# A change to a kernel

A Trainium2 kernel in raw Bass. Each change is traced through the code before it is run; then its result is given, and at the end why.

## The inputs

From the reference program:

~~~python
kernel_name = 'mk_xattn_ffn_d2_seqx_r8_d917f8'
~~~

The reference program's inputs, by name, type and shape:

~~~text
x: float32 [32, 128, 128]
ctx_1024: float32 [32, 77, 128]
mask_SxS2_bk1: bool [128, 77]
mask_BxS2_bf0: bool [32, 77]
L0_xattn_Wq: float32 [128, 128]
L0_xattn_bq: float32 [128]
L0_xattn_Wk: float32 [128, 128]
L0_xattn_bk: float32 [128]
L0_xattn_Wv: float32 [128, 128]
L0_xattn_bv: float32 [128]
L0_xattn_Wo: float32 [128, 128]
L0_xattn_bo: float32 [128]
L0_ffn_Wg: float32 [8, 128]
L0_ffn_W1: float32 [8, 128, 512]
L0_ffn_W2: float32 [8, 512, 128]
L1_xattn_q_w: float32 [128, 128]
L1_xattn_q_b: float32 [128]
L1_xattn_k_w: float32 [128, 128]
L1_xattn_k_b: float32 [128]
L1_xattn_v_w: float32 [128, 128]
L1_xattn_v_b: float32 [128]
L1_xattn_o_w: float32 [128, 128]
L1_xattn_o_b: float32 [128]
L1_ffn_gate_w: float32 [8, 128]
L1_ffn_gate_b: float32 [8]
L1_ffn_w1: float32 [8, 128, 176]
L1_ffn_b1: float32 [8, 176]
L1_ffn_w3: float32 [8, 128, 176]
L1_ffn_b3: float32 [8, 176]
L1_ffn_w2: float32 [8, 176, 128]
L1_ffn_b2: float32 [8, 128]
L1_ffn_sw1: float32 [128, 176]
L1_ffn_sb1: float32 [176]
L1_ffn_sw3: float32 [128, 176]
L1_ffn_sb3: float32 [176]
L1_ffn_sw2: float32 [176, 128]
L1_ffn_sb2: float32 [128]
~~~

## The kernel

This version passes the check below. Parts that the changes do not touch are left out, as marked.

~~~python
from contextlib import ExitStack
import numpy as np
import concourse.bass as bass
from concourse import mybir
F32 = mybir.dt.float32
BF16 = mybir.dt.bfloat16
U8 = mybir.dt.uint8
U32 = mybir.dt.uint32
ALU = mybir.AluOpType
ACT = mybir.ActivationFunctionType
AX = mybir.AxisListType
B, T, D = 32, 128, 128
TK = 77
H, DH = 16, 8
G, J = 4, 4
# ... lines 16 to 23 left out
E = E0
N = B * T
NBP = 128
NB = 2 * D
SLOTS = 2 * N // 128 + E - 1
PAST = SLOTS - 2 * N // 128
REGION = N + 128
SHARED = E * REGION + PAST * 128
RW = 132
X0, IDX, WGT = 1, D + 1, D + 2
# ... lines 34 to 36 left out
C_HALF, C_EPS, C_BEFORE, C_SLOT, C_FIRST = 472, 476, 480, 616, 688
C_V1, C_V2 = 704, 720
C_END = 728
NR = 3
CTAIL = J * TK - 256
CROWS = 2 * CTAIL
# ... lines 43 to 45 left out
def shape_constants():
# ... lines 47 to 52 left out
    half = DH // 2
# ... lines 54 to 60 left out
    for g in range(G):
        odd = g % 2
        for part in range(2):
            heads = (CHUNK_AT[odd][part] - GK * odd + p) // TK
            half = part ^ odd
            for slot in range(2):
                c[:, C_V1 + (4 * part + g) * 2 + slot] = heads == 2 * half + slot
        c[:, C_V2 + g] = heads == 1 + odd
        c[:, C_V2 + G + g] = (p >= CTAIL * odd) & (p < CTAIL * odd + CTAIL)
    c[:, C_SLOT:C_SLOT + SLOTS] = np.arange(SLOTS)
    c[:, C_FIRST:C_FIRST + E] = np.arange(E) * REGION
    return c
# ... lines 73 to 79 stand in the diff
KEYS_AT = ((), (10, 14, 18, 22, 26, 28, 30))
CHOOSE_AT = ((9, 13, 17, 19), (11, 15, 19, 23, 27, 29, 31))
LATE_AT = ((22, 24, 26, 28, 30), ())
RANK_AT = ((10, 14, 18, 20, 23, 25, 27, 29, 31, 33, 35), (12, 16, 20, 24, 28, 30, 32, 34, 36))
KB = 6
KCH = -(-B // KB)
# ... lines 86 to 92 stand in the diff
FRONT_AT = {"divide": (("v", 0, 1),), "turn last but one": (("v", 1, 2),), "products last but one": (("k", 0, 2),),
            "turn last": (("v", 2, 3),), "products last": (("v", 3, 5),), "rank last": (("k", 2, KCH), ("v", 5, VCH))}
COPIES_AT = {"turn last but one": (("v", 0, 1),), "products last but one": (("v", 1, 2), ("k", 0, 1)), "normalise last": (("k", 1, 2),),
             "turn last": (("v", 2, 3),), "products last": (("v", 3, 4),), "choose last": (("v", 4, 5),),
             "rank last": (("k", 2, KCH), ("v", 5, VCH))}
# ... lines 98 to 100 left out
def group_of(groups, n):
    return [g for g, (b0, size, _, _) in enumerate(groups) if b0 <= n < b0 + size][0]
def ring_slot(groups, n):
    b0, _, at, _ = groups[group_of(groups, n)]
    return at + n - b0
def tenant_before(groups, g):
    _, size, at, _ = groups[g]
# ... lines 108 to 111 left out
def lane(groups, g):
    return groups[g][3]
def in_lane(groups, g):
    return sum(size for i, (_, size, _, at) in enumerate(groups) if at == lane(groups, g) and i <= g)
# ... lines 116 to 128 left out
        for g, (b0, size, _, _) in enumerate(GROUPS_AT[layer]):
# ... lines 130 to 142 left out
class Steps:
    def __init__(self, sem):
        self.sem, self.n = sem, 0
    def mark(self, ins):
        self.n += 1
        ins.then_inc(self.sem, 1)
    def wait(self, eng):
        eng.wait_ge(self.sem, self.n)
    def then(self, eng, ins):
        self.mark(ins)
        self.wait(eng)
def attention(nc, st, layer, w):
    rope = layer == 1
    groups = GROUPS_AT[layer]
    START = -6 if rope else -4
    ctx, sh = st["ctx"], st["shared"]
    def sb(name, shape, dt=F32):
        return ctx.enter_context(nc.sbuf_tensor(f"{name}_{layer}", shape, dt))
    def sem(name):
        return ctx.enter_context(nc.semaphore(f"{name}_{layer}"))
    x, cst, identb = st["x"], st["cst"], st["identb"]
# ... lines 164 to 181 left out
    pos, carry, posk, posf, posi = sh["pos"], sh["carry"], sh["posk"], sh["posf"], sh["posi"]
# ... lines 183 to 224 left out
    products_taken = sem("products_taken")
# ... lines 226 to 235 left out
    dve_step = sem("dve_step")
# ... lines 237 to 242 left out
    scattered = st["scattered"][layer]
# ... lines 244 to 252 left out
    maps_done = sem("maps_done")
    n_const = 16 * (4 if rope else 5)
    rows = w["rows"]
# ... lines 256 to 259 left out
    def wait(eng, s, value):
        if value > 0:
            eng.wait_ge(s, value)
    def row(n):
        return x[:, n, :]
    def fill_up(eng, experts):
        eng.wait_ge(st["maps_ready"], layer + 1)
        for e in experts:
            count = 128 * (1 if e < E - 1 else 1 + PAST)
            first = nc.s_assert_within(eng.value_load(st["fill"][0:1, e:e + 1]), 0, (e + 1) * REGION - 128,
                                       skip_runtime_bounds_check_because="a region has room for all the tokens")
            eng.dma_start(rows[bass.ds(first, count), :], st["filling"][e * 128:e * 128 + count, :]).then_inc(filled, 16)
# ... lines 272 to 278 left out
    def sync(sp):
        def load_results(j):
            wait(sp, x_taken, j - 1)
# ... lines 282 to 287 left out
        else:
# ... lines 289 to 294 left out
            for at, (b0, b1) in enumerate(((2, 8), (8, B))):
                sp.dma_start(x[:, b0:b1, :], st["x_dram"][:, b0:b1, :]).then_inc(st["x_in"][1 + at], 16)
# ... lines 297 to 315 left out
    def shared_turned(eng, n):
        eng.wait_ge(rows_turned, turns_of(n))
    def rows_scattered(eng):
        for g in last_of_lanes(groups):
            eng.wait_ge(scattered[lane(groups, g)], 32 * in_lane(groups, g))
# ... lines 321 to 330 stand in the diff
        sp.dma_start(ctxT[:, 0:2 * KB * TK], st["ctxT_dram"][:, 0:2 * KB * TK]).then_inc(ctx_in[0], 16)
    def early_loads(sp):
        sp.dma_start(W[:, :, :], w["W"]).then_inc(consts_in, 16)
        sp.dma_start(cols[:, :], w["cols"]).then_inc(consts_in, 16)
        sp.dma_start(bv[:, :], w["bv"].partition_broadcast(128)).then_inc(consts_in, 16)
        sp.dma_start(gb[:, :], w["gb"].partition_broadcast(128)).then_inc(consts_in, 16)
    def gpsimd(pool):
        steps = Steps(pool_step)
        zero = st["zero"]
        if not rope:
            nc.gpsimd.memset(mv[:, :, :, :], 1.0).then_inc(mv_set, 1)
            steps.then(pool, nc.gpsimd.memset(vm[:, :, :, :], 0.0))
            steps.then(pool, nc.gpsimd.memset(raw[:, 2 * G:3 * G, :, :], 0.0))
# ... lines 344 to 355 left out
        if rope:
            nc.gpsimd.tensor_copy(bandb[:, :], cst[:, C_BAND:C_BAND + TK]).then_inc(masks_set, 1)
        def norms(k):
            t = (k + 4) // 2
            pool.wait_ge(mv_ready, t + 1)
            wait(pool, rstd_ready, t)
# ... lines 362 to 365 left out
            nc.gpsimd.tensor_tensor(nmr[:, t % 2, :], negm[:, :], rstd[:, t % 2, :], ALU.mult).then_inc(rstd_ready, 1)
        def keys(n):
            pool.wait_ge(k_turned, n // KB + 1)
            wait(pool, s_ready, n - 1)
# ... lines 370 to 373 left out
            nc.gpsimd.tensor_tensor(
                kexp[:, n % 2, :, :], kT[:, n * TK:(n + 1) * TK].unsqueeze(1).broadcast_to([128, J, TK]),
                cst[:, C_HM:C_HM + J].unsqueeze(2).broadcast_to([128, J, TK]), ALU.mult).then_inc(kexp_ready, 1)
        def padded_values(n):
            values_moved(pool, n)
            wait(pool, pv_done, n - 1)
            own = vm[:, n % 2, :, :]
# ... lines 381 to 384 left out
            nc.gpsimd.tensor_tensor(
                slots_of_lasts(n % 2)[:, :, :, 0:DH], raw[:, 4:12, n, :].rearrange("p (c q) d -> p c q d", q=2),
                in_last.unsqueeze(3).broadcast_to([128, 4, 2, DH]),
                ALU.mult).then_inc(vm_ready, 1)
        def take_results(j):
            pool.wait_ge(results_in[j % 2], 32 * (j // 2) + 32)
            wait(pool, x_taken, j)
            y = [yc[:, j % 2, k, :, :] for k in range(2)]
            steps.then(pool, nc.gpsimd.tensor_tensor(y[0], y[0], y[1], ALU.add))
            xb = x[:, 2 * j:2 * j + 2, :]
            nc.gpsimd.tensor_tensor(xb, xb, y[0], ALU.add).then_inc(x_taken, 1)
        def turn_queries(n):
            pool.wait_ge(products_taken, n + 1)
            nc.gpsimd.tensor_tensor(qT[:, n % 2, :], qcs[:, n % 2, 0, :], qcs[:, n % 2, 1, :], ALU.add).then_inc(q_set, 1)
        def index(g):
            b0, size, at, _ = groups[g]
            pool.wait_ge(rows_ready, b0 + size)
            h = tenant_before(groups, g)
            if h is not None:
                pool.wait_ge(scattered[lane(groups, h)], 32 * in_lane(groups, h))
# ... lines 405 to 407 left out
        def scatter(n):
# ... lines 409 to 413 left out
            for k in range(2):
                nc.gpsimd.indirect_dma_start(rows[:, :], bass.IndirectOffsetOnAxis(posi[:, k, n:n + 1], 0),
                                             out_rows[:, ring_slot(groups, n), k, :], None).then_inc(scattered[lane(groups, g)], 16)
        sends = sent_in(layer)
        for k in range(START, B + 6):
# ... lines 419 to 428 left out
            if rope and k == B:
                pool.wait_ge(kexp_ready, B)
                nc.gpsimd.memset(sh["hT2"][:, :, 256:512], 1.0).then_inc(st["w1_less"], 1)
# ... lines 432 to 445 left out
    MOVED = (0, B) if rope else (0, 8, B)
# ... lines 447 to 451 left out
    def bias_values(pool, c):
# ... lines 453 to 456 left out
        nc.gpsimd.tensor_tensor(some, some, biases, ALU.add).then_inc(v_copied, 1)
    def moves_before(i):
        return 16 * len(VALUE_PARTS) * (i + 2 * layer)
    def move_values(sp, i):
        b0, b1 = MOVED[i:i + 2]
        wait(sp, st["raw_in"], moves_before(i))
        if rope:
            sp.wait_ge(v_copied, 2 * VCH)
        else:
            sp.wait_ge(mv_set, 3)
            sp.wait_ge(v_copied, b1 // VB)
        for r0, r1, chunk, head, k0 in VALUE_PARTS:
            sp.dma_start(raw[r0:r1, chunk:chunk + 3:2, b0:b1, :].rearrange("r c b d -> r c (b d)"),
                         vs[k0:k0 + r1 - r0, head:head + 9:8, b0:b1, :].rearrange("k h b d -> k h (b d)")).then_inc(st["raw_in"], 16)
    def values_moved(eng, n):
        eng.wait_ge(st["raw_in"], moves_before([i for i, b1 in enumerate(MOVED[1:]) if n < b1][0] + 1))
# ... lines 473 to 475 left out
    def weights_in_place(eng):
        eng.wait_ge(consts_in, n_const)
# ... lines 478 to 487 left out
    def scalar(act):
# ... lines 489 to 496 left out
        def router_rows(n):
# ... lines 498 to 501 left out
            if h is not None and n == groups[g][0] and h not in [tenant_before(groups, i) for i in range(g)]:
                act.wait_ge(scattered[lane(groups, h)], 32 * in_lane(groups, h))
# ... lines 504 to 520 left out
        def exps(n, r):
            q, rows_of, count = n * NR + r, CROWS if r == 2 else 128, 2 if r == 2 else G
# ... lines 523 to 579 left out
    def turn_keys(dve, i):
        c, part = i // 3, i % 3
# ... lines 582 to 591 left out
        else:
            turns.wait(dve)
            nc.vector.tensor_tensor(kc, kc, kr, ALU.add).then_inc(k_turned, 1)
    def vector(dve):
        steps = Steps(dve_step)
        V = nc.vector
        dve.wait_ge(st["consts_in"], st["n_consts"])
        def do(ins):
            steps.then(dve, ins)
        def first_results(j):
# ... lines 602 to 604 left out
            xb = x[:, 2 * j:2 * j + 2, :]
            V.tensor_tensor(xb, xb, y[0], ALU.add).then_inc(x_taken, 1)
        def norm_stats(k):
            j, p, t = (k + 4) // 2, (k - 4) // 2, (k + 4) // 2
            of = [(s, 2 * j + s) for s in range(2) if live(2 * j)] + [(2 + s, 2 * p + s) for s in range(2) if live(2 * p)]
# ... lines 610 to 614 left out
            if live(2 * p):
                dve.wait_ge(products_taken, k + 2)
# ... lines 617 to 633 left out
        def shift_logits(g):
# ... lines 635 to 637 left out
            V.tensor_tensor(shift[:, 0:size, :], logits, over_e(best[:, 0:size], size), ALU.subtract).then_inc(shift_ready, 1)
# ... lines 639 to 646 left out
        def choose(g):
            b0, size, at, _ = groups[g]
# ... lines 649 to 659 left out
            V.tensor_tensor(both[:, 0:size, :], oh[:, 0, 0:size, :], oh[:, 1, 0:size, :], ALU.add).then_inc(both_ready, 1)
            if not rope:
                V.tensor_tensor(gap[:, 0, 0:size], topv[:, b0:b0 + size, 1], topv[:, b0:b0 + size, 0], ALU.subtract).then_inc(shift_ready, 1)
# ... lines 663 to 671 left out
        def place(g, taken):
            b0, size, at, _ = groups[g]
# ... lines 674 to 679 left out
            dve.wait_ge(products_taken, taken)
# ... lines 681 to 683 left out
            V.tensor_copy(posi[:, :, b0:b0 + size], posf[:, :, 0:size]).then_inc(pos_ready, 1)
        def router(k):
            if k in SOFTMAX_AT[layer] + KEYS_AT[layer] + CHOOSE_AT[layer]:
                dve.wait_ge(products_taken, k + 2)
# ... lines 688 to 697 left out
        def take_products(k):
# ... lines 699 to 707 left out
            last.then_inc(products_taken, 1)
            if k in RANK and k > B + 1:
                place(RANK.index(k), k + 3)
        def softmax_shift(n):
            dve.wait_ge(s_ready, n + 1)
            sc = S[:, :, 0:GK].rearrange("p g (j k) -> p g j k", k=TK)
            do(V.tensor_reduce(mx[:, :].rearrange("p (g j) -> p g j", g=G), sc, AX.X, ALU.max))
            V.tensor_tensor(
                pr[:, n % 2, :, :].rearrange("p (g j) k -> p g j k", g=G), sc,
                mx[:, :].rearrange("p (g j) -> p g j", g=G).unsqueeze(3).broadcast_to([128, G, J, TK]),
                ALU.subtract).then_inc(sub_done, 1)
        def normalise(n):
            heads = O.rearrange("p (h c) -> p h c", h=H)
            dve.wait_ge(o_ready, n + 1)
            do(V.reciprocal(rden[:, :], heads[:, :, DH]))
            V.scalar_tensor_tensor(
# ... lines 724 to 729 stand in the diff
            dve.wait_ge(mv_set, 3)
        else:
            dve.wait_ge(consts_in, n_const)
        def before_scores(k):
            if k == -4 and not rope:
                bias1, part, rest = st["bias"], st["bias_parts"], st["bias_rest"]
                do(V.tensor_copy(part[:, 0, :], bias1[:, :]))
                do(V.tensor_tensor(rest[:, 0, :], bias1[:, :], part[:, 0, :], ALU.subtract))
                do(V.tensor_copy(part[:, 1, :], rest[:, 0, :]))
                do(V.tensor_tensor(rest[:, 1, :], rest[:, 0, :], part[:, 1, :], ALU.subtract))
                V.tensor_copy(part[:, 2, :], rest[:, 1, :]).then_inc(st["bias_split"], 1)
                dve.wait_ge(ctx_in[0], 48)
                dve.wait_ge(consts_in, n_const)
                V.tensor_scalar(negA[:, :], am8[:, :], MASKED, None, ALU.mult)
                V.tensor_scalar(negP[:, :], pad8[:, :], MASKED, None, ALU.mult).then_inc(masks_set, 1)
                V.tensor_scalar(keepA[:, :], amT8[:, :], -1.0, 1.0, ALU.mult, ALU.add)
                V.tensor_scalar(keepP[:, :], padT8[:, :], -1.0, 1.0, ALU.mult, ALU.add).then_inc(masks_set, 1)
# ... lines 747 to 751 left out
        for k in range(START, B + 1):
# ... lines 753 to 760 left out
            if not rope and -4 <= k < 0:
                for c in (2 * k + 8, 2 * k + 9):
                    dve.wait_ge(v_ready, c + 1)
                    V.tensor_tensor(vs[:, :, c * VB:(c + 1) * VB, :], projected(c), biases, ALU.add).then_inc(v_copied, 1)
            if live(k):
                softmax_shift(k)
            if k - 1 in RANK:
                place(RANK.index(k - 1), k + 2)
            if k < B:
                router(k)
            if -2 <= k:
                take_products(k)
# ... lines 773 to 778 stand in the diff
            if step == "divide":
                normalise(B - 1)
                dve.wait_ge(products_taken, B + 3)
                if rope:
                    shift_logits(last - 1)
                    place(RANK.index(B), B + 3)
                else:
                    choose(last - 1)
            if step == "turn last but one" and rope:
                softmax_logits(last - 1)
            if step == "products last but one":
# ... lines 790 to 797 left out
            if step == "products last":
                take_products(LT)
                dve.wait_ge(products_taken, LT + 3)
# ... lines 801 to 811 left out
        steps.wait(dve)
        fill, tmap, cu, big = st["fill"], st["tiles"], st["tiles_u"], sh["big"]
        first = cst[:, C_FIRST:C_FIRST + E]
        end = carry[:, len(groups) % 2, :]
        do(V.tensor_copy(fill[:, :], end))
        dve.sem_inc(st["maps_ready"], 1)
        do(V.tensor_tensor(tmap[:, 0, :], end, first, ALU.subtract))
        do(V.tensor_scalar(cu[:, 0, :], tmap[:, 0, :], 127.0, None, ALU.add))
        do(V.tensor_scalar(cu[:, 1, :], cu[:, 0, :], 7, None, ALU.logical_shift_right))
# ... lines 821 to 842 stand in the diff
            wait(pe, k_copied, c - 1)
        moving = ctxT[:, k_chunk(c)]
        banks = k_banks(c)
        last = nc.tensor.matmul(banks[0], wt["k"], moving, start=True, stop=True)
# ... lines 847 to 849 left out
    def project_values(pe, c):
        if not rope and c < 2:
            pe.wait_ge(k_copied, KCH)
        wait(pe, v_copied, c - 1)
# ... lines 854 to 865 left out
    def keys_copied(eng):
        eng.wait_ge(k_copied, KCH)
    def tensor(pe):
        def scores(n):
            if rope:
                pe.wait_ge(q_set, n + 1)
            else:
                pe.wait_ge(products_taken, n + 1)
            pe.wait_ge(kexp_ready, n + 1)
            wait(pe, sub_done, n)
# ... lines 876 to 883 left out
        def transpose_group(n, r):
# ... lines 885 to 889 left out
            wait(pe, exp_done, q - 1)
# ... lines 891 to 899 left out
        def value_group(n, i):
            if i == 0:
                pe.wait_ge(vm_ready, n + 1)
                wait(pe, norm_done, n)
            pe.wait_ge(exp_done, n * NR + (1, 2, 2, 3)[i])
            block, rows_of = (0, 8, 4, 12)[i], CROWS if i == 3 else 128
            for g in range(G):
                half = i // 2 ^ g % 2
# ... lines 908 to 917 left out
        def turn_rows(k):
            wait(pe, products_taken, k + 2)
# ... lines 920 to 939 left out
        def products(k):
# ... lines 941 to 945 left out
            elif k < B + 2 or k == LT and not rope:
                wait(pe, turned_copied, min(k, B + 2) + 3)
            else:
                pe.wait_ge(products_taken, k + 2)
# ... lines 950 to 1010 left out
        for step in TAIL:
            if step == "divide":
                turn_output(B - 1)
            if step == "turn last but one":
                turn_rows(B + 1)
            if step == "products last but one":
# ... lines 1017 to 1019 left out
            if step == "turn last":
                turn_rows(LT)
            if step == "products last":
                products(LT)
            if step == "rank last":
# ... lines 1025 to 1036 stand in the diff
    FC = 4
    ctx, sh = st["ctx"], st["shared"]
    def sem(name):
        return ctx.enter_context(nc.semaphore(f"{name}_e0"))
    cst, emap, rowmap = st["cst"], st["emap"], st["rowmap"]
    ident = cst[:, C_ID:C_ID + 128]
    W1, W2 = w["W1"], w["W2"]
    xs, xi, xsT, ys, w1s = sh["xs"], sh["xi"], sh["xsT"], sh["ys"], sh["w1s"]
    hT = sh["hT"][:, :, 0:FC, :]
    S = sh["S"]
# ... lines 1047 to 1049 left out
    xi_copied = sem("xi_copied")
    xsT_ready, xsT_copied = sem("xsT_ready"), sem("xsT_copied")
    hT_ready, hT_copied = sem("hT_ready"), sem("hT_copied")
    yp_ready, ys_ready = sem("yp_ready"), sem("ys_ready")
    ys_out = st["ys_out"][0]
    w1_copied = sem("w1_copied")
    rows, results = w["rows"], w["results"]
    def wait(eng, s, value):
        if value > 0:
            eng.wait_ge(s, value)
# ... lines 1060 to 1067 left out
    def first_row(sp):
        return row_of(sp, 0)
    def load(sp, n, row=None):
        s = n % U
        wait(sp, xsT_ready, n - (U - 1))
        wait(sp, xi_copied, n - U + 1)
        wait(sp, ys_ready, n - U + 1)
        r = row_of(sp, n) if row is None else row
        sp.dma_start(xs[:, s, :], rows[bass.ds(r, 128), :]).then_inc(xs_in[s], 16)
    def results_stored(sp):
        for s in range(U):
            sp.wait_ge(ys_out[s], 16 * len([m for m in range(SLOTS) if m % U == s]))
    def lasts_in(sp):
        for half, to in enumerate(sh["lasts"]):
            sp.dma_start(to, st["lasts_dram"][:, half * (E // 2) * CW:(half + 1) * (E // 2) * CW]).then_inc(st["lasts_in"][half], 16)
        sp.dma_start(sh["qT"][:, :, :], st["qlast_dram"]).then_inc(st["lasts_in"][1], 16)
    def gpsimd(pool):
        def note(n):
            s = n % U
            wait(pool, ys_out[s], 16 * (n // U))
            pool.wait_ge(xs_in[s], 16 * (n // U) + 16)
            nc.gpsimd.tensor_tensor(xi[:, s:s + 1], xs[:, s, IDX:IDX + 1].bitcast(U32), st["zero"][:, 0:1], ALU.add).then_inc(xi_copied, 1)
        def send(n):
            s = n % U
            pool.wait_ge(ys_ready, n + 1)
            pool.wait_ge(xi_copied, n + 1)
            nc.gpsimd.indirect_dma_start(results[:, :], bass.IndirectOffsetOnAxis(xi[:, s:s + 1], 0), ys[:, s, :], None)\
                .then_inc(ys_out[s], 16)
        def less_last(e):
            half, at = e // (E // 2), e % (E // 2)
            pool.wait_ge(st["weights_in"], st["n_weights"])
            pool.wait_ge(st["lasts_in"][half], 16 * (half + 1))
            we = st["W1r"][:, e, :]
            nc.gpsimd.tensor_tensor(we, we, sh["lasts"][half][:, at * CW:(at + 1) * CW], ALU.subtract).then_inc(st["w1_less"], 1)
        def queries_less_last():
            pool.wait_ge(st["lasts_in"][1], 32)
            st["a1_weights_in"](pool)
            for at, which in ((0, 0), (1, 4)):
                wq = st["a1_W"][:, which, :]
                nc.gpsimd.tensor_tensor(wq, wq, sh["qT"][:, at, :], ALU.subtract).then_inc(st["w1_less"], 1)
# ... lines 1108 to 1118 left out
    def scalar(act):
        act.wait_ge(st["weights_in"], st["n_weights"])
        def x_copy(n):
            act.wait_ge(xsT_ready, n + 1)
# ... lines 1123 to 1134 left out
    def vector(dve):
        V = nc.vector
        def w1_copy(n):
            wait(dve, hT_ready, n - 1)
            e = expert(dve, n)
            V.tensor_copy(w1s[:, n % 2, 0:F0], W1[:, bass.ds(e, 1), :].rearrange("p a f -> p (a f)")).then_inc(w1_copied, 1)
        def y_copy(n):
            wait(dve, ys_out[n % U], 16 * (n // U))
            dve.wait_ge(yp_ready, n + 1)
            dve.wait_ge(xs_in[n % U], 16 * (n // U) + 16)
            V.tensor_scalar(ys[:, n % U, :], yp, xs[:, n % U, WGT:WGT + 1], None, ALU.mult).then_inc(ys_ready, 1)
# ... lines 1146 to 1153 left out
    def tensor(pe):
        pe.wait_ge(st["weights_in"], st["n_weights"])
        pe.wait_ge(st["bias_in"], 16)
        def take(n):
            pe.wait_ge(xs_in[n % U], 16 * (n // U) + 16)
            wait(pe, xsT_copied, n)
            nc.tensor.transpose(xTp, xs[:, n % U, X0:X0 + D], ident).then_inc(xsT_ready, 1)
# ... lines 1161 to 1167 left out
        def narrow(n, e):
            pe.wait_ge(hT_copied, n + 1)
            wait(pe, ys_ready, n)
# ... lines 1171 to 1179 left out
        maps_set(pe)
        of = {0: expert(pe, 0), 1: expert(pe, 1)}
        for n in range(SLOTS + 1):
            if live(n):
                widen(n)
            if live(n + 2):
                take(n + 2)
                of[n + 2] = expert(pe, n + 2)
            if live(n - 1):
                narrow(n - 1, of.pop(n - 1))
            yield n
    return {"load": load, "first_row": first_row, "results_stored": results_stored, "lasts_in": lasts_in, "gpsimd": gpsimd,
            "scalar": scalar, "vector": vector, "tensor": tensor}
# ... lines 1193 to 1199 stand in the diff
    NU = len(UNITS)
    PIECES = ((4, 8), (8, 16), (16, 24), (24, 32), (0, 4))
    STORES = ((0, 8), (8, 16), (16, 24), (24, 28), (28, 32))
    ctx, sh = st["ctx"], st["shared"]
    def sem(name):
        return ctx.enter_context(nc.semaphore(f"{name}_e1"))
# ... lines 1206 to 1217 stand in the diff
    yp_ready, ys_ready, z_ready = sem("yp_ready"), sem("ys_ready"), sem("z_ready")
# ... lines 1219 to 1225 stand in the diff
            eng.wait_ge(s, value)
    def live(u):
        return 0 <= u < NU
    def is_routed(u):
        return live(u) and UNITS[u][0] == "routed"
    def tiles_of(u):
        return range(UNITS[u][1], UNITS[u][1] + UNITS[u][2])
    def tiles_through(u):
        return sum(size for what, _, size in UNITS[:max(u, -1) + 1] if what == "routed")
    def pairs_through(u):
        return len([1 for what, _, _ in UNITS[:max(u, -1) + 1] if what == "shared"])
    def ac(u, half):
        size = UNITS[u][2] * 128
        return S[:, 2 * (u % 2), half * 256:half * 256 + size]
    def tails(u, first):
        size = UNITS[u][2] * 128
        return S[first:first + TAILF, 2 * (u % 2) + 1, 0:size]
    def head(t, u):
        return t[:, u % 2, 0:UNITS[u][2] * 128]
    def tail(t, u):
        return t[0:TAILF, u % 2, 256:256 + UNITS[u][2] * 128]
    def xTp(r):
        return sh["M0"][:, 0:2 * 128].rearrange("p (a t) -> p a t", t=128)
    def yp(u):
        return ptp[u % 2][:, 0:2, :]
    def expert(eng, i):
        return nc.s_assert_within(eng.value_load(emap[0:1, i:i + 1]), 0, E - 1,
                                  skip_runtime_bounds_check_because="VectorE bounds the map's entries by E - 1")
    def row_of(eng, i):
        return nc.s_assert_within(eng.value_load(rowmap[0:1, i:i + 1]), 0, SHARED - 128,
                                  skip_runtime_bounds_check_because="the map's rows are those of its experts' tiles")
# ... lines 1257 to 1267 stand in the diff
        eng.wait_ge(xs_in[i % XU], first_use[i % XU] + 16 * (i // XU) + 16)
    def results_stored(sp):
        for s in range(U):
            sp.wait_ge(ys_out[s], 16 * len([i for i in range(SLOTS) if i % U == s]))
    def combine(sp):
        def load_results(c):
            b0, b1 = PIECES[c]
            for k in range(2):
# ... lines 1276 to 1282 stand in the diff
            load_results(c)
        for b0, b1 in STORES:
# ... lines 1285 to 1308 stand in the diff
        act.wait_ge(st["w1_less"], E + 3)
        def x_copy(u):
            r = u - ROUTED_AT
            size = UNITS[u][2]
            act.wait_ge(xsT_ready, r + 1)
            nc.scalar.activation(xsT[:, r % 3, 0:size, :], xTp(r)[:, 0:size, :], ACT.Copy).then_inc(xsT_copied, 1)
        def c_copy(u):
            act.wait_ge(up_ready, u + 1)
            wait(act, hm_ready, 2 * u - 2)
# ... lines 1318 to 1323 left out
        def silu(u):
            act.wait_ge(hm_ready, 2 * u + 1)
            wait(act, yp_ready, u - 1)
# ... lines 1327 to 1341 left out
    def vector(dve):
        V = nc.vector
        steps = Steps(dve_step)
        def w1_copies(u):
            wait(dve, up_ready, u - 1)
            for at, i in enumerate(tiles_of(u)):
                e = expert(dve, i)
                V.tensor_copy(w1s[:, u % 2, at, :], W1r[:, bass.ds(e, 1), :].rearrange("p a f -> p (a f)")).then_inc(w1_copied, 1)
        def hidden(u):
            wait(dve, hT_ready, u - 1)
            for part, (into, a, c) in enumerate(((head(hm, u), ac(u, 0), head(cs, u)), (tail(hm, u), tails(u, 0), tail(cs, u)))):
                dve.wait_ge(cs_ready, 2 * u + part + 1)
                if is_routed(u):
                    V.tensor_tensor(into, a, c, ALU.mult).then_inc(hm_ready, 1)
                else:
                    bias = bsh[0:TAILF, 2:3] if part else bsh[:, 0:1]
                    V.scalar_tensor_tensor(into, a, bias, c, ALU.add, ALU.mult).then_inc(hm_ready, 1)
        def results_of(u):
            if is_routed(u):
                for at, i in enumerate(tiles_of(u)):
                    wait(dve, ys_out[i % U], 16 * (i // U))
                    dve.wait_ge(yp_ready, u + 1)
                    in_place(dve, i)
                    V.tensor_scalar(ys[:, i % U, :], yp(u)[:, at, :], xs[:, i % XU, WGT:WGT + 1], None, ALU.mult).then_inc(ys_ready, 1)
            else:
                b = UNITS[u][1]
                x_updated(dve, b + 1)
                dve.wait_ge(yp_ready, u + 1)
                xb = x[:, b:b + 2, :]
                V.tensor_tensor(xb, xb, yp(u), ALU.add).then_inc(z_ready, 1)
        def add_results(half):
            b0 = half * HU
            c = [c for c, (p0, p1) in enumerate(PIECES) if p0 <= b0 < p1][0]
# ... lines 1375 to 1382 stand in the diff
            if live(u):
                hidden(u)
# ... lines 1385 to 1393 stand in the diff
        def take(u):
            r = u - ROUTED_AT
            wait(pe, xsT_copied, r)
            for at, i in enumerate(tiles_of(u)):
                in_place(pe, i)
                last = nc.tensor.transpose(xTp(r)[:, at, :], xs[:, i % XU, 0:D], ident)
            last.then_inc(xsT_ready, 1)
        def widen(u):
            wait(pe, hm_ready, 2 * u - 2)
            bank, spare = S[:, 2 * (u % 2), :], S[:, 2 * (u % 2) + 1, :]
            outs = (bank[:, 0:256], bank[:, 256:512], spare[:, 0:256])
            if is_routed(u):
                r = u - ROUTED_AT
# ... lines 1407 to 1418 left out
        def narrow(u, of):
            pe.wait_ge(hT_ready, u + 1)
            if is_routed(u - 2):
                pe.wait_ge(ys_ready, tiles_through(u - 2))
            elif live(u - 2):
                pe.wait_ge(z_ready, pairs_through(u - 2))
            for at in range(UNITS[u][2]):
                w2 = W2[:, E, :, :] if not of else W2[:, bass.ds(of[at], 1), :, :].rearrange("p a c d -> p (a c) d")
# ... lines 1427 to 1429 left out
            last.then_inc(yp_ready, 1)
        of = {}
        for u in range(NU + 2):
            if live(u):
# ... lines 1434 to 1446 stand in the diff
                take(ROUTED_AT + 1)
            yield u
    return {"load": load, "first_row": first_row, "combine": combine, "gpsimd": gpsimd, "scalar": scalar,
            "vector": vector, "tensor": tensor}
def build(nc, dram):
    with ExitStack() as ctx:
        def sb(name, shape, dt=F32):
            return ctx.enter_context(nc.sbuf_tensor(name, shape, dt))
        def pb(name, shape):
            return ctx.enter_context(nc.psum_tensor(name, shape, F32))
        I32 = mybir.dt.int32
        st = {"ctx": ctx, "x": sb("x_res", [128, B, D]), "cst": sb("cst", [128, C_END]), "identb": sb("identb", [128, 128], BF16),
              "Wg": [sb(f"Wg{l}", [128, E]) for l in range(2)],
              "dest": sb("dest", [128, B, 2], U32), "fill": sb("fill", [128, E], I32),
              "out_rows": sb("out_rows", [128, RING, 2, RW]), "onesb": sb("onesb", [128, 128], BF16),
# ... lines 1462 to 1467 stand in the diff
        parts = sb("parts", [128, NB], BF16)
        st["parts"], st["parts_dram"] = parts, nc.dram_tensor("bias_parts", (3, NB), BF16, kind="Internal").ap()
        st["bias"], st["bias_parts"], st["bias_rest"] = (sb("bias", [NBP, NB // NBP]), sb("bias_p", [NBP, 3, NB // NBP], BF16),
                                                         sb("bias_r", [NBP, 2, NB // NBP]))
        st["three"] = sb("three", [128, 128], BF16)
        first_w = sb("first_w", [128, 2 * E * F0])
        half = E * F0
        w0 = {"W1": first_w[:, 0:half].rearrange("p (e f) -> p e f", e=E),
              "W2": first_w[:, half:2 * half].rearrange("p (e c d) -> p e c d", e=E, d=D)}
        w1 = {"W2": sb("W2_1", [128, E + 1, 2, D])}
        st["W1r"], st["W1s"], st["bsh"] = sb("W1r", [128, E, CW]), sb("W1s", [128, CW]), sb("bsh", [128, 4])
        st["xall"], st["lasts_dram"] = sb("xall", [128, B * T]), dram["e1_lasts"]
# ... lines 1480 to 1483 left out
        sh = {"kT": kTb, "vs": st["xall"][0:TK, :].rearrange("k (h b d) -> k h b d", h=H, d=DH), "raw": sb("raw", [128, 3 * G, B, DH]), "pr": prb[:, :].rearrange("p (s h k) -> p s h k", s=2, h=H), "ctxT": early,
# ... lines 1485 to 1492 left out
              "carry": sb("carry", [128, 2, E]), "posk": sb("posk", [128, 2, 8, E]), "posf": sb("posf", [128, 2, 8]),
              "posi": sb("posi", [128, 2, B], U32), "swap": swapb,
              "xs": sb("xs", [128, 16, RW]), "xi": sb("xi", [128, 8], U32),
# ... lines 1496 to 1520 left out
        st["scattered"] = [[ctx.enter_context(nc.semaphore(f"scattered{l}_{g}")) for g in range(LANES)] for l in range(2)]
        st["ys_out"] = [[ctx.enter_context(nc.semaphore(f"ys_out{l}_{s}")) for s in range(8)] for l in range(2)]
        rows = [nc.dram_tensor(f"rows{l}", (SHARED, RW), F32, kind="Internal").ap() for l in range(2)]
        results = [nc.dram_tensor(f"results{l}", (2 * N + (E + PAST) * 128, D), F32, kind="Internal").ap() for l in range(2)]
        st["x_dram"] = dram["x"].rearrange("b t d -> t b d")
        st["out_dram"] = dram["out"].rearrange("b t d -> t b d")
        names = ("W", "cols", "bv")
        a0 = attention(nc, st, 0, {**{k: dram[f"a0_{k}"] for k in names + ("am", "amT", "pad", "padT")},
                                   "rows": rows[0], "prefetch": prefetch})
# ... lines 1530 to 1536 stand in the diff
        def with_slots(part, slots):
            for k in part:
                for _ in range(SLOTS_AT.get(k, 0)):
                    next(slots)
# ... lines 1541 to 1543 left out
        def _(sp):
            a0["first_loads"](sp)
            sp.dma_start(st["cst"][:, :], dram["cst"]).then_inc(st["consts_in"], 16)
# ... lines 1547 to 1552 left out
            a1["early_loads"](sp)
            row = a0["rows_in_place"](sp, e0["first_row"])
            e0["load"](sp, 0, row)
            for n in range(1, SLOTS):
                e0["load"](sp, n)
                if n == 12:
                    e0["lasts_in"](sp)
                if n == 36:
# ... lines 1561 to 1569 stand in the diff
        def _(pool):
            nc.gpsimd.memset(st["one"][:, :], 1.0).then_inc(st["consts_in"], 1)
            nc.gpsimd.memset(st["three"][:, :], 1.0).then_inc(st["consts_in"], 1)
            nc.gpsimd.memset(parts[:, :], 0.0).then_inc(st["consts_in"], 1)
            nc.gpsimd.memset(st["zero"][:, :], 0).then_inc(st["consts_in"], 1)
            run(a0["gpsimd"](pool))
            e0["gpsimd"](pool)
            run(a1["gpsimd"](pool))
            e1["gpsimd"](pool)
# ... lines 1579 to 1586 left out
        def _(dve):
            dve.wait_ge(st["consts_in"], st["n_consts"])
            nc.vector.tensor_copy(st["identb"][:, :], st["cst"][:, C_ID:C_ID + 128]).then_inc(st["ident_ready"], 1)
# ... lines 1590 to 1602 left out
def layout(v):
# ... lines 1604 to 1621 left out
    for i, (at, cols) in enumerate(((0, np.arange(D)), (4, swap))):
        rows = np.concatenate([a[q + "q_b"][cols][None], a[q + "q_w"][cols].T], 0)
# ... lines 1624 to 1634 left out
    for at, k, first, size in ((0, "1", 0, 128), (128, "3", 0, 128), (256, "1", 128, TAILF), (320, "3", 128, TAILF)):
# ... lines 1636 to 1657 left out
~~~

## The check

Each version is built for the chip and then run in the instruction-level simulator with its race detector on. The run must end, and the outputs must be finite and agree with the reference within bounds. A version can fail by a data race, a semaphore race, a deadlock, NaN or inf, wrong values, a read of memory that it has not written, or a refusal by the build. The simulator fills memory that was never written with NaN and refuses most reads of bytes that still belong to an earlier tile.

## Change 1, to the kernel above

~~~diff
--- before.py
+++ after.py
@@ -73,7 +73,7 @@
 GROUPS_AT = (
     ((0, 4, 0, 0), (4, 4, 4, 1), (8, 4, 8, 2), (12, 2, 12, 3), (14, 4, 0, 0), (18, 2, 14, 3), (20, 2, 4, 3), (22, 2, 6, 3),
      (24, 2, 8, 3), (26, 2, 10, 3), (28, 4, 0, 3)),
-    ((0, 4, 0, 0), (4, 4, 4, 1), (8, 4, 8, 2), (12, 4, 12, 3), (16, 4, 0, 0), (20, 2, 4, 1), (22, 2, 6, 2), (24, 4, 8, 3), (28, 4, 12, 0)))
+    ((0, 4, 0, 0), (4, 4, 4, 1), (8, 4, 8, 2), (12, 4, 12, 3), (16, 4, 0, 0), (20, 2, 4, 1), (22, 2, 6, 1), (24, 4, 8, 2), (28, 4, 12, 3)))
 RING = 16
 LANES = 4
 SOFTMAX_AT = ((), (9, 13, 17, 21, 25, 27, 29))
@@ -86,7 +86,9 @@
 VB = 4
 VCH = B // VB
 VW = 32
-SHARED_FIRST = 22
+SHARED_FIRST = 16
+EARLY, EARLY_GROUPS, EARLY_AT = 24, 4, 20
+ADDS_AFTER = 4
 TAIL = ("divide", "turn last but one", "products last but one", "normalise last", "turn last", "products last", "softmax last",
         "choose last", "rank last", "fills", "tiles", "maps")
 LAST_TURN = (B + 2, B + 3)
@@ -321,10 +323,12 @@
     def rows_in_place(sp, first_row):
         fill_up(sp, range(E - 1, -1, -1))
         maps_set(sp)
-        row = first_row(sp)
+        row = first_row(sp) if first_row else None
+        rows_landed(sp)
+        return row
+    def rows_landed(sp):
         rows_scattered(sp)
         sp.wait_ge(filled, 16 * E)
-        return row
     def first_loads(sp):
         sp.dma_start(W[:, :, :], w["W"]).then_inc(ctx_in[0], 16)
         sp.dma_start(cols[:, :], w["cols"]).then_inc(ctx_in[0], 16)
@@ -724,6 +728,35 @@
                 an[:, :].rearrange("p (h d) -> p h d", d=DH), heads[:, :, 0:DH],
                 1.0 if rope else nz[:, n:n + 1], rden[:, :].unsqueeze(2).broadcast_to([128, H, DH]),
                 ALU.mult, ALU.mult).then_inc(norm_done, 1)
+        def slots_of(size):
+            def by_slot(a):
+                return a.unsqueeze(2).broadcast_to([128, size, E - 1])
+            def by_expert(a):
+                return a.unsqueeze(1).broadcast_to([128, size, E - 1])
+            return by_slot, by_expert
+        def early_map(part):
+            full, cu, eb = st["full"], st["full_u"], st["early_big"]
+            slot, by, of = cst[:, C_SLOT:C_SLOT + EARLY], *slots_of(EARLY)
+            if part == 0:
+                do(V.tensor_tensor(full[:, 0, :], carry[:, EARLY_GROUPS % 2, :], cst[:, C_FIRST:C_FIRST + E], ALU.subtract))
+                do(V.tensor_copy(cu[:, 0, :], full[:, 0, :]))
+                do(V.tensor_scalar(cu[:, 1, :], cu[:, 0, :], 7, None, ALU.logical_shift_right))
+                do(V.tensor_copy(full[:, 0, :], cu[:, 1, :]))
+                do(V.tensor_tensor_scan(full[:, 1, :], st["one"][:, :], full[:, 0, :], 0.0, ALU.mult, ALU.add))
+                steps.mark(V.tensor_scalar(full[:, 2, :], full[:, 1, :], float(EARLY), None, ALU.min))
+                do(V.tensor_scalar(full[:, 0, :], full[:, 0, :], -128.0, float(REGION), ALU.mult, ALU.add))
+            if part == 1:
+                do(V.tensor_tensor(eb[:, 0, :, 0:E - 1], by(slot), of(full[:, 1, 0:E - 1]), ALU.is_ge))
+                steps.mark(V.tensor_reduce(st["early_slot"][:, 0, :], eb[:, 0, :, 0:E - 1], AX.X, ALU.add))
+                do(V.tensor_tensor(eb[:, 1, :, 0:E - 1], eb[:, 0, :, 0:E - 1], of(full[:, 0, 0:E - 1]), ALU.mult))
+                do(V.tensor_reduce(st["early_slot"][:, 1, :], eb[:, 1, :, 0:E - 1], AX.X, ALU.add))
+            if part == 2:
+                steps.mark(V.tensor_copy(st["emap"][:, 0:EARLY], st["early_slot"][:, 0, :]))
+                do(V.scalar_tensor_tensor(st["early_slot"][:, 1, :], slot, 128.0, st["early_slot"][:, 1, :], ALU.mult, ALU.add))
+                V.tensor_copy(st["rowmap"][:, 0:EARLY], st["early_slot"][:, 1, :]).then_inc(maps_done, 1)
+                steps.mark(V.tensor_scalar(st["first128"][:, :], full[:, 2, 0:1], 128.0, None, ALU.mult))
+                steps.mark(V.tensor_tensor(full[:, 0, 0:E - 1], full[:, 2, 1:E], full[:, 2, 0:E - 1], ALU.subtract))
+                dve.wait_ge(maps_done, 1)
         steps.mark(V.tensor_copy(carry[:, 0, :], cst[:, C_FIRST:C_FIRST + E]))
         if not rope:
             steps.mark(V.tensor_copy(beforeb[:, :], cst[:, C_BEFORE:C_BEFORE + 128]))
@@ -773,6 +806,9 @@
             if k in LATE_AT[layer]:
                 dve.wait_ge(products_taken, k + 3)
                 choose(chosen.index(k))
+            if rope and EARLY_AT < k <= EARLY_AT + 3:
+                dve.wait_ge(products_taken, k + 3)
+                early_map(k - EARLY_AT - 1)
             yield k
         last = len(groups) - 1
         for step in TAIL[:TAIL.index("fills")]:
@@ -821,22 +857,26 @@
         do(V.tensor_copy(tmap[:, 1, :], cu[:, 1, :]))
         do(V.tensor_tensor_scan(tmap[:, 2, :], st["one"][:, :], tmap[:, 1, :], 0.0, ALU.mult, ALU.add))
         yield "fills"
+        count, done = (SLOTS - EARLY, EARLY) if rope else (SLOTS, 0)
+        by_slot, by_expert = slots_of(count)
+        slot, some_big = cst[:, C_SLOT:C_SLOT + count], big[:, :, 0:count, 0:E - 1]
+        slot_e, slot_row = st["slot_f"][:, 0, 0:count], st["slot_f"][:, 1, 0:count]
         do(V.tensor_scalar(tmap[:, 3, :], tmap[:, 1, :], -128.0, float(REGION), ALU.mult, ALU.add))
-        def by_slot(a):
-            return a.unsqueeze(2).broadcast_to([128, SLOTS, E - 1])
-        def by_expert(a):
-            return a.unsqueeze(1).broadcast_to([128, SLOTS, E - 1])
-        slot = cst[:, C_SLOT:C_SLOT + SLOTS]
-        slot_e, slot_row = st["slot_f"][:, 0, :], st["slot_f"][:, 1, :]
-        do(V.tensor_tensor(big[:, 0, :, 0:E - 1], by_slot(slot), by_expert(tmap[:, 2, 0:E - 1]), ALU.is_ge))
-        do(V.tensor_reduce(slot_e, big[:, 0, :, 0:E - 1], AX.X, ALU.add))
+        if rope:
+            full = st["full"]
+            do(V.tensor_tensor(tmap[:, 2, :], tmap[:, 2, :], full[:, 2, :], ALU.subtract))
+            do(V.scalar_tensor_tensor(tmap[:, 3, 0:E - 1], full[:, 0, 0:E - 1], 128.0, tmap[:, 3, 0:E - 1], ALU.mult, ALU.add))
+        do(V.tensor_tensor(some_big[:, 0], by_slot(slot), by_expert(tmap[:, 2, 0:E - 1]), ALU.is_ge))
+        do(V.tensor_reduce(slot_e, some_big[:, 0], AX.X, ALU.add))
         yield "tiles"
-        steps.mark(V.tensor_copy(st["emap"][:, 0:SLOTS], slot_e))
-        do(V.tensor_tensor(big[:, 1, :, 0:E - 1], big[:, 0, :, 0:E - 1], by_expert(tmap[:, 3, 0:E - 1]), ALU.mult))
-        do(V.tensor_reduce(slot_row, big[:, 1, :, 0:E - 1], AX.X, ALU.add))
+        steps.mark(V.tensor_copy(st["emap"][:, done:SLOTS], slot_e))
+        do(V.tensor_tensor(some_big[:, 1], some_big[:, 0], by_expert(tmap[:, 3, 0:E - 1]), ALU.mult))
+        do(V.tensor_reduce(slot_row, some_big[:, 1], AX.X, ALU.add))
+        if rope:
+            do(V.tensor_scalar(slot_row, slot_row, st["first128"][:, 0:1], None, ALU.add))
         do(V.scalar_tensor_tensor(slot_row, slot, 128.0, slot_row, ALU.mult, ALU.add))
-        V.tensor_copy(st["rowmap"][:, 0:SLOTS], slot_row).then_inc(maps_done, 1)
-        dve.wait_ge(maps_done, 1)
+        V.tensor_copy(st["rowmap"][:, done:SLOTS], slot_row).then_inc(maps_done, 1)
+        dve.wait_ge(maps_done, 2 if rope else 1)
         yield "maps"
     def project_keys(pe, c):
         if rope:
@@ -1025,12 +1065,18 @@
                 products(LT + 1)
             yield step
     def maps_set(eng):
+        eng.wait_ge(maps_done, 2 if rope else 1)
+    def early_set(eng):
         eng.wait_ge(maps_done, 1)
+    def early_rows(sp):
+        for g in range(EARLY_GROUPS):
+            sp.wait_ge(scattered[lane(groups, g)], 32 * in_lane(groups, g))
     def x_updated(dve, n):
         dve.wait_ge(products_taken, n + 5)
     return {"sync": sync, "gpsimd": gpsimd, "scalar": scalar, "vector": vector, "tensor": tensor, "early_loads": early_loads,
             "early_copies": early_copies, "turn_keys": turn_keys, "early_products": early_products, "keys_copied": keys_copied,
-            "shared_turned": shared_turned, "rows_in_place": rows_in_place, "x_updated": x_updated, "maps_set": maps_set, "first_loads": first_loads,
+            "shared_turned": shared_turned, "rows_in_place": rows_in_place,
+            "early_set": early_set, "early_rows": early_rows, "fill_up": fill_up, "rows_landed": rows_landed, "x_updated": x_updated, "maps_set": maps_set, "first_loads": first_loads,
             "rows_scattered": rows_scattered}
 def experts(nc, st, w, maps_set, rows_scattered):
     U = 8
@@ -1193,7 +1239,8 @@
 UNITS = [("shared", b, 2) for b in range(0, SHARED_FIRST, 2)] + \
         [("routed", i, min(2, SLOTS - i)) for i in range(0, SLOTS, 2)] + [("shared", b, 2) for b in range(SHARED_FIRST, B, 2)]
 ROUTED_AT = SHARED_FIRST // 2
-def gated_experts(nc, st, w, maps_set, x_updated, shared_turned):
+ADDS_FROM = ROUTED_AT + len(range(0, SLOTS, 2)) + ADDS_AFTER
+def gated_experts(nc, st, w, early_set, maps_set, x_updated, shared_turned):
     U = 8
     XU = 16
     HU = 4
@@ -1206,12 +1253,11 @@
     x, cst, emap, rowmap = st["x"], st["cst"], st["emap"], st["rowmap"]
     ident = cst[:, C_ID:C_ID + 128]
     W1r, W1s, W2, bsh = st["W1r"], st["W1s"], w["W2"], st["bsh"]
-    xs, xi, ys, yg, xall = sh["xs"], sh["xi"], sh["ys"], sh["yg"], st["xall"]
+    xs, ys, yg, xall = sh["xs"], sh["ys"], sh["yg"], st["xall"]
     xsT, cs, hm, hT, w1s = sh["xsT2"], sh["cs"], sh["hm"], sh["hT2"], sh["w1s2"]
     S, ptp = sh["S"], sh["ptp"]
     xs_in = st["xs_in"] + [sem(f"xs_in{s}") for s in range(8, XU)]
     first_use = [16 * len(range(s, SLOTS, 8)) for s in range(8)] + [0] * 8
-    xi_copied = sem("xi_copied")
     xsT_ready, xsT_copied = sem("xsT_ready"), sem("xsT_copied")
     w1_copied = sem("w1_copied")
     up_ready, cs_ready, hm_ready, hT_ready = sem("up_ready"), sem("cs_ready"), sem("hm_ready"), sem("hT_ready")
@@ -1219,7 +1265,7 @@
     ys_out = st["ys_out"][1]
     results_in = [sem(f"results_in{c}") for c in range(4)] + [st["pairs_in"]]
     landed = [32] * 4 + [32 * (NP // 2) + 32]
-    dve_step = sem("dve_step")
+    x_done, dve_step = sem("x_done"), sem("dve_step")
     rows, results = w["rows"], w["results"]
     def wait(eng, s, value):
         if value > 0:
@@ -1257,11 +1303,11 @@
     def first_row(sp):
         return row_of(sp, 0)
     def load(sp, i, row=None):
-        s, r = i % XU, (i - XU) // 2
+        s, before = i % XU, i - XU
         if i >= XU:
-            sp.wait_ge(xsT_ready, r + 1)
-            sp.wait_ge(xi_copied, r + 1)
-            sp.wait_ge(ys_ready, i - XU + 1)
+            sp.wait_ge(xsT_ready, before // 2 + 1)
+            sp.wait_ge(ys_ready, before + 1)
+            sp.wait_ge(ys_out[before % U], 16 * (before // U) + 16)
         at = row_of(sp, i) if row is None else row
         sp.dma_start(xs[:, s, :], rows[bass.ds(at, 128), :]).then_inc(xs_in[s], 16)
     def in_place(eng, i):
@@ -1276,7 +1322,7 @@
                 sp.dma_start(yg[:, k, b0:b1, :], results[k * N:(k + 1) * N, :].rearrange("(b p) d -> p b d", p=128)
                              [:, b0:b1, :]).then_inc(results_in[c], 16)
         def store(b0, b1):
-            sp.wait_ge(z_ready, pairs_through(NU - 1) + b1 // HU)
+            sp.wait_ge(x_done, b1 // HU)
             sp.dma_start(st["out_dram"][:, b0:b1, :], x[:, b0:b1, :]).then_inc(st["x_out"], 16)
         results_stored(sp)
         for c in (4, 0, 1, 2, 3):
@@ -1285,24 +1331,12 @@
             store(b0, b1)
         sp.wait_ge(st["x_out"], 16 * len(STORES))
     def gpsimd(pool):
-        def note(r):
-            own = range(2 * r, min(2 * r + 2, SLOTS))
-            for i in own:
-                wait(pool, ys_out[i % U], 16 * (i // U))
-                in_place(pool, i)
-            s, xat, size = own[0] % U, own[0] % XU, len(own)
-            nc.gpsimd.tensor_tensor(xi[:, s:s + size], xs[:, xat:xat + size, IDX].bitcast(U32), st["zero"][:, 0:size], ALU.add)\
-                .then_inc(xi_copied, 1)
         def send(i):
-            s = i % U
+            s, place = i % U, xs[:, i % XU, IDX:IDX + 1].bitcast(U32)
+            in_place(pool, i)
             pool.wait_ge(ys_ready, i + 1)
-            pool.wait_ge(xi_copied, i // 2 + 1)
-            nc.gpsimd.indirect_dma_start(results[:, :], bass.IndirectOffsetOnAxis(xi[:, s:s + 1], 0), ys[:, s, :], None)\
-                .then_inc(ys_out[s], 16)
-        note(0)
+            nc.gpsimd.indirect_dma_start(results[:, :], bass.IndirectOffsetOnAxis(place, 0), ys[:, s, :], None).then_inc(ys_out[s], 16)
         for i in range(SLOTS):
-            if i % 2 == 0 and i + 2 < SLOTS:
-                note(i // 2 + 1)
             send(i)
     def scalar(act):
         act.wait_ge(st["weights_in"], st["n_weights"])
@@ -1375,8 +1409,9 @@
             dve.wait_ge(results_in[c], landed[c])
             xb = x[:, b0:b0 + HU, :]
             steps.then(dve, V.tensor_tensor(xb, xb, yg[:, 0, b0:b0 + HU, :], ALU.add))
-            V.tensor_tensor(xb, xb, yg[:, 1, b0:b0 + HU, :], ALU.add).then_inc(z_ready, 1)
+            V.tensor_tensor(xb, xb, yg[:, 1, b0:b0 + HU, :], ALU.add).then_inc(x_done, 1)
         dve.wait_ge(st["w1_less"], E)
+        halves = 0
         for u in range(NU + 2):
             if is_routed(u + 1):
                 w1_copies(u + 1)
@@ -1385,9 +1420,13 @@
             yield u
             if live(u - 2):
                 results_of(u - 2)
+            if u - 2 >= ADDS_FROM and halves < SHARED_FIRST // HU:
+                dve.wait_ge(z_ready, ROUTED_AT)
+                add_results(halves)
+                halves += 1
             yield u
         dve.wait_ge(z_ready, pairs_through(NU - 1))
-        for half in range(B // HU):
+        for half in range(halves, B // HU):
             add_results(half)
     def tensor(pe):
         pe.wait_ge(st["weights_in"], st["n_weights"])
@@ -1434,13 +1473,15 @@
                 widen(u)
             yield u
             if u >= ROUTED_AT and is_routed(u + 2):
+                if UNITS[u + 2][1] == EARLY:
+                    maps_set(pe)
                 take(u + 2)
                 of[u + 2] = [expert(pe, i) for i in tiles_of(u + 2)]
             if live(u - 2) and u != ROUTED_AT:
                 narrow(u - 2, of.pop(u - 2, None))
             if u == ROUTED_AT - 1:
                 narrow(u - 1, None)
-                maps_set(pe)
+                early_set(pe)
                 for v in (ROUTED_AT, ROUTED_AT + 1):
                     of[v] = [expert(pe, i) for i in tiles_of(v)]
                 take(ROUTED_AT)
@@ -1462,6 +1503,8 @@
               "beforeb": sb("beforeb", [128, 128], BF16), "mv": sb("mv", [128, 2, 4, 2]), "vm": sb("vm", [128, 2, 16, VW]),
               "tiles": sb("tiles", [128, 4, E]), "tiles_u": sb("tiles_u", [128, 2, E], U32), "one": sb("one", [128, E]), "zero": sb("zero", [128, E], U32),
               "slot_f": sb("slot_f", [128, 2, SLOTS]),
+              "full": sb("full", [128, 3, E]), "full_u": sb("full_u", [128, 2, E], U32), "early_big": sb("early_big", [128, 2, EARLY, E]),
+              "early_slot": sb("early_slot", [128, 2, EARLY]), "first128": sb("first128", [128, 1]),
               "emap": sb("emap", [128, SLOTS], I32), "rowmap": sb("rowmap", [128, SLOTS], I32)}
         st["filling"] = dram["filling"]
         st["ctxT_dram"], st["n_consts"], st["n_weights"] = dram["ctxT"], 16 * 5 + 4, 16 * 6
@@ -1530,7 +1573,7 @@
         e0 = experts(nc, st, {**w0, "rows": rows[0], "results": results[0]}, a0["maps_set"], a0["rows_scattered"])
         a1 = attention(nc, st, 1, {**{k: dram[f"a1_{k}"] for k in names}, "gb": dram["e1_gb"], "rows": rows[1],
                                    "results": results[0], "prefetch": []})
-        e1 = gated_experts(nc, st, {**w1, "rows": rows[1], "results": results[1]}, a1["maps_set"], a1["x_updated"], a1["shared_turned"])
+        e1 = gated_experts(nc, st, {**w1, "rows": rows[1], "results": results[1]}, a1["early_set"], a1["maps_set"], a1["x_updated"], a1["shared_turned"])
         def run(part):
             for _ in part:
                 pass
@@ -1561,9 +1604,16 @@
                     st["move_values"](sp, 0)
             e0["results_stored"](sp)
             run(a1["sync"](sp))
-            row = a1["rows_in_place"](sp, e1["first_row"])
-            e1["load"](sp, 0, row)
-            for i in range(1, SLOTS):
+            a1["early_set"](sp)
+            a1["early_rows"](sp)
+            for i in range(min(16, EARLY)):
+                e1["load"](sp, i)
+            a1["fill_up"](sp, range(E - 1, -1, -1))
+            for i in range(16, EARLY):
+                e1["load"](sp, i)
+            a1["maps_set"](sp)
+            a1["rows_landed"](sp)
+            for i in range(EARLY, SLOTS):
                 e1["load"](sp, i)
             e1["combine"](sp)
         @block.gpsimd
~~~

### Trace

1. The diff, hunk by hunk.
 - `GROUPS_AT[1]`: the last three groups take lanes 1, 2, 3 instead of 2, 3, 0.
 - Constants: `SHARED_FIRST` 22 to 16; `EARLY, EARLY_GROUPS, EARLY_AT = 24, 4, 20`; `ADDS_AFTER`.
 - `rows_in_place` is split and `rows_landed` is added.
 - `early_map(part)` writes `full`, `full_u`, `early_big`, `early_slot`, `first128`, `emap[0:24]`, `rowmap[0:24]` and increments `maps_done`.
 - The vector loop calls it at k = 21, 22, 23.
 - The late map covers slots 24 up to `SLOTS` and subtracts the early tiles.
 - `maps_set` waits for 2; `early_set` and `early_rows` are new.
 - e1: `xi` and `note` go, `send` takes offsets from `xs`, `load` waits on `ys_out`, `x_done` replaces part of `z_ready`, and some additions move forward.
 - PE: `early_set` at `ROUTED_AT - 1`, `maps_set` at the unit starting at tile 24.
 - Five small SBUF tensors; SP order becomes early loads, fills, late loads.

2. Lanes. In layer 1, lanes 0 to 3 hold groups (0,4), (1,5,6), (2,7), (3,8). `early_rows` waits 32·4 = 128 on each lane. Can a later group's increments stand in for the first group's? Group 4 reuses ring slots 0..3, so `index(4)` waits lane 0 at 128 before its scatters. Groups 5, 7 and 8 likewise wait lanes 1, 2 and 3 at 128. Group 6 follows group 5 on the pool. Each wait for 128 therefore means that the first group has landed.

3. Numbers. N = 4096, so 2N/128 = 64 and `SLOTS` = 63 + E. `C_FIRST - C_SLOT` = 72 allows E up to 9; E = 8 gives 71 and is used below as an example. Four groups place 16·128·2 = 4096 rows, or 32 tiles' worth. Remainders total at most 7·128, so at least 25 full tiles exist. `EARLY` = 24 is safe, provided `carry` really holds four groups.

4. Which state does `carry[:, EARLY_GROUPS % 2, :]` hold at k = 21? The start is `carry[:, 0, :]`, copied from `C_FIRST`. The end is read as `carry[:, len(groups) % 2, :]`, index 1 for nine groups. So the state after group g sits at (g+1) % 2, and after group 3 it sits at index 0, which is the index read.

5. When does `place(3)` run? `RANK_AT[1]` is (12, 16, 20, 24, 28, 30, 32, 34, 36). The `RANK` definition is left out, but the tail's `place(RANK.index(B), B + 3)` fits 32 at index 6, leaving 34 and 36 for the last two. The loop has `if k - 1 in RANK: place(RANK.index(k - 1), k + 2)`. Thus place(0) is at k = 13, place(1) at 17, place(2) at 21, place(3) at 25. `CHOOSE_AT[1]` agrees: group 3 is chosen at k = 23.

6. `EARLY_AT < k <= EARLY_AT + 3` gives k = 21, 22, 23, and part 0 reads `carry` at k = 21. Only groups 0, 1 and 2 have been placed. Index 1 holds the state after group 2; index 0 holds the state after group 1. The map is thus built from two groups: 8·128·2 = 2048 rows, 16 tiles' worth, of which 9 to 16 are full. The wait for `products_taken` does not help, since the fourth group's update of `carry` is later in DVE's own program. `EARLY` = 24 exceeds the count on every schedule.

7. Consequence in the map. Let cum7 be the full tiles of the first seven experts, at most 16. Every slot at or above cum7 gets expert 7, since all seven `is_ge` comparisons are true. Its row is 7·4224 + 128·(slot − cum7). With cum7 = 11 as a middle value, slots 11..23 name expert 7's tiles 0..12. Two groups guarantee only about two such tiles, four groups about four under an even split. The row stays below `SHARED`, so the bound assertion holds.

8. Which rows are written when they are loaded? SP waits `early_set` and `early_rows`, then issues loads 0..15 before `fill_up`. Slot 15 reads tile 4, rows 512..639 of region 7. With about 512 rows there after four groups, this is at or past the written end; a smaller expert 7 makes it worse. Later scatters may supply some rows, but nothing orders them with the load. Loads 16..23 read tiles 5..12. Fills have been issued by then, but `filled` is waited for only in `rows_landed`, after these loads. Both an unwritten read and an unordered read are therefore open. The Trainium skill's DMA page says that only the completion semaphore orders dependent DMAs.

9. Downstream. A row never written carries NaN in X0 columns and WGT, and its `IDX` bits serve as a scatter offset in `send`. The late map also subtracts `full[:, 2, :]`, whose last entry is at most 16 while 24 slots were spent, so tiles of other experts can be dropped. Even where rows happened to exist, the values would be wrong.

10. Direct offsets in `send`: `in_place(pool, i)` precedes the read, and `load` of i+16 waits `ys_out[before % U]` at 16·(before//U)+16, so the slot is not overwritten before the scatter ends. This closes.

11. Moved additions, E = 8: `ADDS_FROM` = 8 + 36 + 4 = 48 and NU = 52, so u − 2 = 48..51 gives four halves, equal to 16/4. Pieces 4, 0, 1, 1 cover them. SP loads these after all `ys_out`, which need routed units only up to 43. No cycle arises. `x_done` rises in order 1..8 and `store` waits b1//4.

12. Other aliasing, such as `M0`, `ys` or `w1s2` against the attention tail, depends on left-out lines and is not used. The new tensors take about 2 KB per partition; the total cannot be formed.

13. Ranking. The certain fault is the early map reading `carry` after two groups instead of four. It sends surplus early slots into expert 7's region past the rows written. The earliest visible effect is forecast to be the load of unwritten `rows` before any fill. A race with the group 4 scatters or the fills is next, then NaN in the outputs, then wrong values. The exact label is less certain than the failure.

Verdict before the run: it reads memory that it has not written, or goes out of bounds (chance of passing: 5 in 100).

### Result

The version produced NaN or inf.

~~~text
NonfiniteError: rows1 has 3300 nan elements, 19.53125%
~~~

## Trying a fix

Steps 6 to 8 name the fault. The 3300 nan elements are 25 rows of RW = 132; 19.53125% makes the read 128 rows, one tile load of `rows1`. `early_map` must start after the fourth group's update of `carry`, so `EARLY_AT` 20 is wrong and the four-group `carry` is needed.

~~~diff
--- before.py
+++ after.py
@@ -88,5 +88,5 @@
 VW = 32
 SHARED_FIRST = 16
-EARLY, EARLY_GROUPS, EARLY_AT = 24, 4, 20
+EARLY, EARLY_GROUPS, EARLY_AT = 24, 4, 24
 ADDS_AFTER = 4
 TAIL = ("divide", "turn last but one", "products last but one", "normalise last", "turn last", "products last", "softmax last",
~~~

Part 0 now runs at k = 25, after the fourth group's update of `carry`, so index 0 of `carry` holds four groups; the update for group 5, the next write of that index, comes at k = 30. At least 25 full tiles cover the 24 early slots. The new risk is an interleaved slot of e1 that reads `emap` or waits for `early_set` before k = 27; the left-out `SLOTS_AT` decides it, though such slots likely fall in the tail. Chance of passing: 82 in 100.

The patched version passed the check.

The pass confirms that moving the three parts to k = 25, 26 and 27 suffices, with no wait added; the patched version was not run on a chip. It cures the fault and keeps the early map, all 24 early slots, loads 0 to 15 issued before the fills and loads 16 to 23 issued after the fills without a wait for them. The map starts four trips later, which gives up part of its head start. The forecast guessed at the left-out `SLOTS_AT`; "At least 25 full tiles" rests on E = 8.

## Why change 1 failed

The deciding rule is the code's: an early map may name only tiles that are full in the groups whose scatters were awaited. Before the change one map was built in the tail, from `carry[:, len(groups) % 2, :]`, and `rows_in_place` waited for every scatter and fill before the first load. By the code a chip would be harmed too, loading rows not yet in place and using a wrong tile split; not run.

The trace in hindsight. Steps 4 to 6 decided it. Step 8 found the load before any fill; the trace called this a read of unwritten memory, and the message reports such a read as NaN. Step 13 put that load first and NaN in the outputs third.

Step 7 is false in "Two groups guarantee only about two such tiles": an even split gives 2048 / 8 = 256 rows, two tiles, but nothing is guaranteed to one expert. Step 9 says more than it shows in "Even where rows happened to exist, the values would be wrong": the surplus slots name expert 7's own region with expert 7's weights, and a full row loaded twice gives the same result twice.

Step 5 rested on the left-out `RANK` definition; E = 8 and "cum7 = 11" were assumptions, and the message does not name the slot. The patched version changes only `EARLY_AT`, so its pass is consistent with steps 10 and 11 in the simulator. Loads 16 to 23 still do not wait for the fills of step 8, which is harmless where the early tiles are full.

To carry over. When a map is built early from a ping-pong running count, work out by loop trip which group's update the indexed half holds, and check that the groups counted supply every slot the map must fill before its loads start.
